# A change to a kernel

A Trainium2 kernel in raw Bass. Each change is traced through the code before it is run; then its result is given, and at the end why.

## The inputs

From the reference program:

~~~python
kernel_name = 'mk_seq_postln_d1_jaxref_r8_26aad3'
_drawn_inputs = setup_inputs
def setup_inputs(seed: int=0):
    np.random.seed(seed)
    _w = jnp.asarray
    def _L0_attn_setup():
        import jax, jax.numpy as jnp
        import numpy as np
        import math
        NUM_HEADS = 8
        D_HEAD = 128
        DEPTH = 1
        LAMBDA_INIT = 0.8 - 0.6 * math.exp(-0.3 * DEPTH)
        EPS = 1e-05
        key = jax.random.key(seed)
        ks = jax.random.split(key, 10)
        B, N, D = (2, 256, 128)
        s = 0.02
        return {'X': jax.random.normal(ks[0], (B, N, D), jnp.float32), 'Wq': jax.random.normal(ks[1], (2 * D_HEAD * NUM_HEADS, D), jnp.float32) * s, 'Wk': jax.random.normal(ks[2], (2 * D_HEAD * NUM_HEADS, D), jnp.float32) * s, 'Wv': jax.random.normal(ks[3], (2 * D_HEAD * NUM_HEADS, D), jnp.float32) * s, 'Wo': jax.random.normal(ks[4], (D, 2 * D_HEAD * NUM_HEADS), jnp.float32) * s, 'lambda_q1': jax.random.normal(ks[5], (NUM_HEADS, D_HEAD), jnp.float32) * 0.1, 'lambda_k1': jax.random.normal(ks[6], (NUM_HEADS, D_HEAD), jnp.float32) * 0.1, 'lambda_q2': jax.random.normal(ks[7], (NUM_HEADS, D_HEAD), jnp.float32) * 0.1, 'lambda_k2': jax.random.normal(ks[8], (NUM_HEADS, D_HEAD), jnp.float32) * 0.1, 'rms_scale': jnp.ones((2 * D_HEAD,), jnp.float32)}
    _L0_attn_in = _L0_attn_setup()
    def _L0_ffn_setup():
        import jax, jax.numpy as jnp
        import numpy as np
        NUM_EXPERTS = 8
        EXPERT_CAPACITY = 2.0
        key = jax.random.key(seed)
        k1, k2, k3, k4 = jax.random.split(key, 4)
        B, T, C, H, E = (4, 512, 128, 512, NUM_EXPERTS)
        x = jax.random.normal(k1, (B, T, C), jnp.float32)
        gate_w = jax.random.normal(k2, (C, E), jnp.float32) * 0.02
        w1 = jax.random.normal(k3, (E, C, H), jnp.float32) * 0.02
        w2 = jax.random.normal(k4, (E, H, C), jnp.float32) * 0.02
        return {'x': x, 'gate_w': gate_w, 'w1': w1, 'w2': w2}
    _L0_ffn_in = _L0_ffn_setup()
    _d = {'L0_attn_X': _L0_attn_in['X'], 'L0_attn_Wq': _L0_attn_in['Wq'], 'L0_attn_Wk': _L0_attn_in['Wk'], 'L0_attn_Wv': _L0_attn_in['Wv'], 'L0_attn_Wo': _L0_attn_in['Wo'], 'L0_attn_lambda_q1': _L0_attn_in['lambda_q1'], 'L0_attn_lambda_k1': _L0_attn_in['lambda_k1'], 'L0_attn_lambda_q2': _L0_attn_in['lambda_q2'], 'L0_attn_lambda_k2': _L0_attn_in['lambda_k2'], 'L0_attn_rms_scale': _L0_attn_in['rms_scale'], 'L0_ffn_gate_w': _L0_ffn_in['gate_w'], 'L0_ffn_w1': _L0_ffn_in['w1'], 'L0_ffn_w2': _L0_ffn_in['w2']}
    _x0 = _d['L0_attn_X']
    _d['L0_attn_X'] = jax.random.normal(jax.random.fold_in(jax.random.key(seed), 1), (2, 1024, 128), dtype=_x0.dtype)
    del _x0
    return _d
def setup_inputs(seed=0):
    import zlib
    import numpy as np
    out = dict(_drawn_inputs(seed))
    spreads = {'L0_attn_rms_scale': (1.0, 0.2)}
    factors = {'L0_attn_lambda_k2': 3.025, 'L0_ffn_gate_w': 5.373, 'L0_ffn_w1': 4.805, 'L0_ffn_w2': 4.739}
    for name, (base, spread) in spreads.items():
        noise = np.random.default_rng([zlib.crc32(name.encode()), seed]).standard_normal(out[name].shape)
        drawn = base * np.exp(spread * noise) if base else spread * noise
        out[name] = jnp.asarray(drawn.astype(out[name].dtype))
    for name, factor in factors.items():
        out[name] = (out[name] * factor).astype(out[name].dtype)
    return out
~~~

## The kernel

This version passes the check below. Parts that the changes do not touch are left out, as marked.

~~~python
import concourse.bass as bass
from concourse import mybir
from contextlib import ExitStack
import math
F32 = mybir.dt.float32
F32R = mybir.dt.float32r
I32 = mybir.dt.int32
BF16 = mybir.dt.bfloat16
ALU = mybir.AluOpType
ACT = mybir.ActivationFunctionType
AX = mybir.AxisListType
def need(eng, sem, value):
# ... lines 13 to 15 left out
def build(nc, X, XT, Wq, Wk, Wv, WvT, WoT, lq1, lk1, lq2, lk2, rms_scale, gate_w, w1, w2, out):
    B, N, D = X.shape
    H, DH = lq1.shape
    DV = 2 * DH
    E = gate_w.shape[1]
    F = w1.shape[2]
    P = 128
    QT = N // P
# ... lines 24 to 26 left out
    BT = H * QT
    GT = 4
    NC = 512
    NCH = N // NC
# ... lines 31 to 40 left out
    JOBS = B * E
    REP = P // E
    LB = REP.bit_length() - 1
    TB = N // REP
# ... lines 45 to 48 left out
    assert LEVELS * LB == 32 and REP == 16 and E * TB == NC and CT == 2 and FT == 4 and NCH == 2
# ... lines 50 to 55 left out
    AB = 4
# ... lines 57 to 61 left out
    G_MEAN = BT + LAG_O - 1
# ... lines 63 to 68 left out
    G_VOTES = [102 + 2 * lv for lv in range(LEVELS)]
    G_TIES, G_LIM, G_OFF, G_TOK = 117, 119, 121, 123
# ... lines 71 to 76 stand in the diff
    def q_count(k, m, c):
        return 4 * k + 2 * c + m + 1
    ctx = ExitStack()
    with ctx:
# ... lines 81 to 86 left out
        xres = sb("xres", [P, B * QT, D])
        xk_hi = sb("xk_hi", [P, B * KT, D], F32R)
        xk_lo = sb("xk_lo", [P, B * KT, D], F32R)
        xt_hi = sb("xt_hi", [P, B * N], F32R)
        xt_lo = sb("xt_lo", [P, B * N], F32R)
        q_hi = sb("q_hi", [P, 2, 2, N], F32R)
        q_lo = sb("q_lo", [P, 2, 2, N], F32R)
        prob = sb("prob", [P, 2, 2, N])
        attn = sb("attn", [P, AB, N])
        at_hi = sb("at_hi", [P, 2, KT, NC], F32R)
        at_lo = sb("at_lo", [P, 2, KT, NC], F32R)
        u_hi = sb("u_hi", [P, NC], F32R)
        u_lo = sb("u_lo", [P, NC], F32R)
# ... lines 100 to 104 left out
        m_hi = sb("m_hi", [P, 2, D], F32R)
# ... lines 106 to 108 left out
        rsum = sb("rsum", [P, B * QT])
        nmean = sb("nmean", [P, B * QT])
# ... lines 111 to 138 left out
        fac_e = sb("fac_e", [P, TILES - END])
        x1 = xres
# ... lines 141 to 148 stand in the diff
        rows = [xg0[:, 0:N], flat[:, 3 * N:4 * N]]
        tie = [xg0[:, N:2 * N], attn[:, 1, :]]
        misc = [xg0[:, N:2 * N], flat[:, N:2 * N]]
        gt, eq, ec, keep, sel, lc = ([misc[b][:, n * TB:(n + 1) * TB] for b in range(B)] for n in range(6))
        vals = [xg0[:, 2 * N:2 * N + TB], flat[:, N + 6 * TB:N + 7 * TB]]
        late = [xg0[:, 0:N], flat[:, 0:N]]
        bd = [late[b][:, 0:E * TB // 2].bitcast(BF16).rearrange("p (e t) -> p e t", t=TB) for b in range(B)]
        sgn = [[late[b][:, (h + 1) * E * TB // 2:(h + 2) * E * TB // 2].bitcast(BF16).rearrange("p (e t) -> p e t", t=TB)
                for h in range(CT)] for b in range(B)]
        acc_2 = attn[:, 1, :].rearrange("p (t d) -> p t d", d=D)
# ... lines 159 to 165 left out
        raws = [a.rearrange("p (w f c) -> p w f c", w=2, f=FT) for a in (raw_a[:, :], *(attn[:, n, :] for n in (0, 2, 3)))]
# ... lines 167 to 169 left out
        u_hi2, u_lo2 = (xk_part(t, 0)[:, 2 * CAP:2 * CAP + NC] for t in (xk_hi, xk_lo))
        yt = [osq[:, n, :] for n in range(2)]
        yr = [a.rearrange("p (k d) -> p k d", d=D)
              for a in (flat[:, N - CAP:N], flat[:, N + 7 * TB:N + 7 * TB + CAP],
                        *(raw_a[:, n * CAP:(n + 1) * CAP] for n in range(4)),
                        *(attn[:, 1, n * CAP:(n + 1) * CAP] for n in range(2)))]
        xg = [a.rearrange("p (e k c) -> p e k c", k=CT, c=XW)
              for a in (xg0[:, :], flat[:, 4 * N - E * CT * XW:4 * N])]
        y_mix = [[t[:, n * CAP:(n + 1) * CAP].rearrange("p (k d) -> p k d", d=D) for t in (u_hi, u_lo)]
                 for n in range(2)]
        sum_t = flat[:, 0:N]
        tok_row = attn[:, 0, :].bitcast(I32)
        one_hot = [[xt_hi[:, 0:N], xt_hi[:, N:2 * N]], [xt_lo[:, 0:N], xt_lo[:, N:2 * N]],
                   *([t[:, 1].rearrange("p k n -> p (k n)")[:, c * N:(c + 1) * N] for c in (2, 3)]
# ... lines 184 to 202 left out
        pr = sb("pr", [P, B, QT, E])
# ... lines 204 to 227 left out
        t_ps = ps("t_ps", [P, NC])
        x_ps = ps("x_ps", [P, NC])
        u_ps = ps("u_ps", [P, NC])
        o_ps = ps("o_ps", [P, NC])
# ... lines 232 to 242 left out
        xt_in = [sem(f"xt_in{n}") for n in range(3)]
        x_in = [sem(f"x_in{b}") for b in range(B)]
        qk_in, vo_in, lam_in_s, rms_in = sem("qk_in"), sem("vo_in"), sem("lam_in_s"), sem("rms_in")
        const_ready, eps_ready, zero_ready = sem("const_ready"), sem("eps_ready"), sem("zero_ready")
        xt_hi_done, xt_split, xk_hi_done, xk_split = (
            sem("xt_hi_done"), sem("xt_split"), sem("xk_hi_done"), sem("xk_split"))
# ... lines 249 to 251 left out
        m_ready, m_hi_done, m_split = sem("m_ready"), sem("m_hi_done"), sem("m_split")
# ... lines 253 to 263 left out
        ln_mean, ln_cent, ln_sq0, ln_sq, ln_ssq0, ln_var, ln_pow, ln_fac, ln_done = (
            sem("ln_mean"), sem("ln_cent"), sem("ln_sq0"), sem("ln_sq"), sem("ln_ssq0"),
            sem("ln_var"), sem("ln_pow"), sem("ln_fac"), sem("ln_done"))
        gate_in, x1t_ready, x1t_copied, gate_ready, gate_step, gate_exp = (
            sem("gate_in"), sem("x1t_ready"), sem("x1t_copied"), sem("gate_ready"), sem("gate_step"), sem("gate_exp"))
# ... lines 269 to 279 left out
        acc_zero, x2_sum, out_done = sem("acc_zero"), sem("x2_sum"), sem("out_done")
        xg_stored, pn_stored = ([sem(f"{n}{b}") for b in range(B)] for n in ("xg_stored", "pn_stored"))
# ... lines 282 to 284 left out
        xg_in = [sem(f"xg_in{q}") for q in range(JOBS)]
# ... lines 286 to 313 left out
        def _(sp):
# ... lines 315 to 319 left out
            def load_qk(k):
                need(sp, m_ready, k)
                sp.dma_start(wq_s[:, :, :], wq_v[k % H]).then_inc(qk_in, 16)
                sp.dma_start(wk_s[:, :, :], wk_v[k % H]).then_inc(qk_in, 16)
            def load_vo(k):
                need(sp, wp_ready, k)
                need(sp, wl_split, k)
                sp.dma_start(wv_s[:, :, :], wv_v[k % H]).then_inc(vo_in, 16)
                sp.dma_start(wvt_s[:, :], wvt_v[k % H]).then_inc(vo_in, 16)
                sp.dma_start(wot_s[:, :, :], wot_v[k % H]).then_inc(vo_in, 16)
            def store_x1(b):
                sp.wait_ge(ln_done, 2 * (b + 1))
                s = slice(b * QT, (b + 1) * QT)
                sp.dma_start(xg_dram[b][:, 0:D].rearrange("(t p) d -> p t d", p=P),
                             x1[:, s, :]).then_inc(xg_stored[b], 16)
                if b == 0:
                    sp.dma_start(acc_dram[0].rearrange("(t p) d -> p t d", p=P),
                                 x1[:, s, :]).then_inc(acc_stored, 16)
            def store_pn(b):
                sp.wait_ge(gate_step, 6 * b + 5)
                with nc.allow_non_contiguous_dma(reason="8 numbers a token, once"):
                    sp.dma_start(xg_dram[b][:, D:XW].rearrange("(t p) e -> p t e", p=P),
                                 pr[:, b]).then_inc(pn_stored[b], 16)
            def store_rows(b):
                sp.wait_ge(rows_copied, 2 * (b + 1))
                sp.dma_start(w_dram[b], rows[b][0:P:REP, :]).then_inc(w_stored, 16)
            def load_vals(b):
                sp.wait_ge(w_stored, 16 * (b + 1))
                sp.dma_start(vals[b], w_dram[b].rearrange("r (j t) -> (r j) t", t=TB)).then_inc(vals_in, 16)
            for n, v in enumerate((lq1, lk1, lq2, lk2)):
                sp.dma_start(lam_in[:, n, :], v).then_inc(lam_in_s, 16)
# ... lines 351 to 357 stand in the diff
            with nc.allow_non_contiguous_dma(reason="256 numbers, once"):
# ... lines 359 to 364 stand in the diff
                         zero[:, :].unsqueeze(1).broadcast_to([P, QT, D])).then_inc(acc_zero, 16)
            for k in range(1, STEPS):
# ... lines 367 to 378 left out
            for e in range(E):
                if 0 < e < RAWS:
                    sp.wait_ge(t_ready, (250, 254, 256)[e - 1])
                if e >= RAWS:
                    sp.wait_ge(w_split, 2 * (e - RAWS + 1))
# ... lines 384 to 388 left out
                sp.dma_start(raws[e % RAWS][:, 0], w1_v[e]).then_inc(w_in[e % RAWS], 16)
                sp.dma_start(raws[e % RAWS][:, 1], w2_v[e]).then_inc(w_in[e % RAWS], 16)
            for n in range(2):
                sp.wait_ge(scattered[n], 16 * CT * E // 2)
            for h in range(2):
                s = slice(h * GT, (h + 1) * GT)
                for n in range(2):
                    dst = x1[:, 0:QT, :] if n == 0 else acc_2
# ... lines 397 to 408 stand in the diff
            pool.memset(ones[:, :], 1.0).then_inc(const_ready, 1)
            pool.memset(neg_half[:, :], -0.5).then_inc(const_ready, 1)
# ... lines 411 to 424 left out
            by_group = grp[:, :].rearrange("p (g j) -> p g j", j=REP)
            pool.wait_ge(topk_const, 4)
            pool.affine_select(out=by_group, in_=by_group, compare_op=ALU.is_ge, fill=0.0, base=0,
                               pattern=[[-REP, E], [0, REP]], channel_multiplier=1).then_inc(topk_const, 1)
            pool.wait_ge(topk_const, 5)
            pool.affine_select(out=by_group, in_=by_group, compare_op=ALU.is_ge, fill=0.0, base=REP - 1,
                               pattern=[[REP, E], [0, REP]], channel_multiplier=-1).then_inc(topk_const, 1)
# ... lines 432 to 438 stand in the diff
                                   ALU.subtract).then_inc(xk_split, 1)
            def ln_factors():
                c = slice(0, QT)
# ... lines 442 to 447 left out
            def ln_pows(n, h):
                c = slice((n % B) * QT + h * GT, (n % B) * QT + (h + 1) * GT)
                pool.wait_ge(ln_var, 2 * n + h)
                pool.tensor_tensor(stat[:, 3, c], stat[:, 1, c], neg_half[:, 0:GT], ALU.pow).then_inc(ln_fac, 1)
            def ln_center(h):
                s = slice(h * GT, (h + 1) * GT)
                pool.wait_ge(ln_mean, 1)
                pool.tensor_tensor(x1[:, s, :], x1[:, s, :], nmean[:, s].unsqueeze(2).broadcast_to([P, GT, D]),
                                   ALU.add).then_inc(ln_cent, 1)
            def ln_end(h):
                s = slice(h * GT, (h + 1) * GT)
                pool.wait_ge(ln_fac, 1)
                pool.tensor_tensor(x1[:, s, :], x1[:, s, :], stat[:, 3, s].unsqueeze(2).broadcast_to([P, GT, D]),
                                   ALU.mult).then_inc(ln_done, 1)
# ... lines 462 to 466 left out
            def factor(t):
# ... lines 468 to 482 left out
                if t % GT == GT - 1:
                    g4 = slice(col - GT + 1, col + 1)
                    pool.wait_ge(s1sq_ready, t + 1)
                    need(pool, var_ready, t + 1 - RING)
                    pool.tensor_tensor(es1[:, g4], s1sq[:, g4], eps_c[:, 0:1].broadcast_to([P, GT]),
# ... lines 488 to 498 left out
            def norm_end(t):
                c, col = slice(t - END, t - END + GT), t % RING
# ... lines 501 to 503 left out
                pool.wait_ge(var_ready, END + (t - END) // GT + 1)
                pool.tensor_tensor(fac_e[:, c], var_e[:, c], neg_half[:, 0:GT], ALU.pow).then_inc(fac_ready, 1)
# ... lines 506 to 513 stand in the diff
                return bass.IndirectOffsetOnAxis(ap=idx[:, q // E, k, q % E:q % E + 1], axis=0)
            def gather_rows(q, k):
# ... lines 516 to 518 left out
                pool.indirect_dma_start(out=xg[b][:, q % E, k, :], out_offset=None, in_=xg_dram[b],
                                        in_offset=where(q, k), bounds_check=N - 1).then_inc(xg_in[q], 16)
# ... lines 521 to 524 left out
            def scatter(q):
# ... lines 526 to 530 left out
                for k in range(CT):
                    pool.indirect_dma_start(out=acc_dram[q % 2], out_offset=where(q, k), in_=yr[q][:, k, :],
                                            in_offset=None, bounds_check=N - 1,
# ... lines 534 to 541 left out
            def w_lower(e):
                pool.wait_ge(w_split, 2 * e)
                for w in range(2):
                    pool.wait_ge(w_hi_done, 2 * e + w + 1)
# ... lines 546 to 553 stand in the diff
                    combine(G - LAG_C)
                if G % QT == AT_WL and G > 0:
                    wl_part(G // QT - 1)
                if G in G_CENT:
                    ln_center(G_CENT.index(G))
                if G == G_FAC:
                    ln_factors()
                if G in G_END:
                    ln_end(G_END.index(G))
# ... lines 563 to 576 left out
            norm_end(END + GT)
            norm_end(END + 2 * GT)
# ... lines 579 to 585 stand in the diff
                w_lower(e)
                if e % 2 == 1:
                    for k in range(CT):
# ... lines 589 to 601 stand in the diff
                    ln_pows(n, h)
        @block.scalar
        def _(act):
            act.wait_ge(lam_sum, 2)
            act.activation(lam_s[:, 2:4], lam_s[:, 0:2], ACT.Exp).then_inc(lam_exp, 1)
            for c in range(NCH):
                act.wait_ge(xt_in[c], 16)
                act.activation(xt_hi[:, c * NC:(c + 1) * NC], xt_raw[0][:, c * NC:(c + 1) * NC],
                               ACT.Copy).then_inc(xt_hi_done, 1)
            def q_round(k, m, c, src):
                act.wait_ge(q_ready, q_count(k, m, c))
                act.activation(q_hi[:, k % 2, m, c * NC:(c + 1) * NC], src, ACT.Copy).then_inc(q_hi_done, 1)
            def ln_squares(n, c):
                j = (n % B) * QT + c
                act.wait_ge(ln_mean, means(n, c))
                act.activation(sq[n][:, c * D:(c + 1) * D], x1[:, j, :], ACT.Square, bias=nmean[:, j:j + 1],
                               accum_out=stat[:, 0, j:j + 1]).then_inc(ln_sq, 1)
            def wh_part(k):
                act.wait_ge(vo_in, 48 * (k + 1))
                need(act, o_ready, QT * (k - 1))
                act.activation(ww_hi[:, k % 2, 0:DV], wvt_s[:, :], ACT.Copy).then_inc(wt_hi_done, 1)
            def at_high(t, half):
                g, c = t // GT, slice((t % GT) * P, (t % GT + 1) * P)
# ... lines 625 to 627 left out
                act.activation(at_hi[:, g % 2, half * GT:(half + 1) * GT, c],
                               t_bank(t, half)[:, :].rearrange("p (k q) -> p k q", q=P),
                               ACT.Copy).then_inc(at_hi_done, 1)
            def exponential(t, m):
# ... lines 632 to 637 left out
                act.activation(prob[:, par, m, :], ring[m][:, :], ACT.Exp, bias=negmax[:, par, m:m + 1],
                               accum_out=sums).then_inc(prob_ready, 1)
            def scale(t):
                par = t % 2
                act.wait_ge(coef_ready, t + 1)
                act.activation(prob[:, par, 1, :], prob[:, par, 1, :], ACT.Copy,
                               scale=coef[:, par:par + 1]).then_inc(scaled_ready, 1)
            def u_high(g):
                act.wait_ge(u_ready, g + 1)
                need(act, o_ready, GT * (g if g < 30 else g - 1))
                act.activation(u_parts(g)[0], (u_ps if g < 31 else o_ps)[:, :], ACT.Copy).then_inc(u_hi_done, 1)
# ... lines 649 to 656 left out
            def x1t_copy(b, h):
                act.wait_ge(x1t_ready, 2 * b + h + 1)
                act.activation(x1t[b][:, h * NC:(h + 1) * NC], half_ps[b][h][:, :], ACT.Copy).then_inc(x1t_copied, 1)
            def gate_exps(b):
                act.wait_ge(gate_step, 6 * b + 2)
# ... lines 662 to 669 stand in the diff
            def signs(b, h):
                act.wait_ge(cum_ready, CT * b + h + 1)
                act.activation(sgn[b][h], cum_ps[b][h][:, :].rearrange("p (e t) -> p e t", t=TB), ACT.Sign,
                               bias=slot_neg[:, h:h + 1]).then_inc(sgn_ready, 1)
            def w_round(e):
                for w in range(2):
                    if w == 0:
                        act.wait_ge(w_in[e], 32)
                    act.activation(w_hi[e][:, w], raws[e][:, w], ACT.Copy).then_inc(w_hi_done, 1)
            def xs_round(q):
                act.wait_ge(xs_ready, q + 1)
                need(act, up_ready, 2 * (q - 1))
                act.activation(xs_hi[q % 2], xs_ps[q % 2], ACT.Copy).then_inc(xs_hi_done, 1)
            def y_scale(y):
# ... lines 684 to 686 left out
                if y == 6:
                    act.wait_ge(hit_ready, LEVELS * B)
                for k in range(CT):
                    act.activation(yr[y][:, k, :], yo_ps[:, k * D:(k + 1) * D], ACT.Copy,
                                   scale=xg[0][:, y, k, D + y:D + y + 1]).then_inc(y_scaled, 1)
            def ffn(n):
                q, half = n // 2, n % 2
                if half == 0 and 0 <= q - 2 < JOBS:
                    act.wait_ge(down_ready, q - 1)
                    need(act, y_ready, q - 3)
                    act.activation(yt[q % 2], dn_ps, ACT.Copy).then_inc(yt_copied, 1)
                if half == 1 and 0 <= q - 2 < E:
                    y_scale(q - 2)
                if n == 2 * E:
                    xs_round(E)
                if half == 0 and q + 1 < JOBS and q + 1 != E:
                    xs_round(q + 1)
                if q < JOBS:
                    f = slice(2 * half, 2 * half + 2)
                    act.wait_ge(up_ready, n + 1)
                    need(act, down_ready, q - 1)
# ... lines 708 to 727 stand in the diff
                    x1t_copy(0, G_XT.index(G - 1))
                if G - 1 in G_ROWS:
                    rows_copy(0, G_ROWS.index(G - 1))
                if G - 1 in G_CUM:
                    signs(0, G_CUM.index(G - 1))
# ... lines 733 to 773 left out
            for c in range(QT):
                ln_squares(1, c)
# ... lines 776 to 781 left out
            for n in range(LAST[LEVELS - 1] + 2):
                ffn(n)
            signs(1, 0)
# ... lines 785 to 793 stand in the diff
                ln_squares(3, c)
        @block.vector
        def _(dve):
            own = grp[:, :].rearrange("p (e j) -> p e j", j=REP)[:, :, 0]
# ... lines 798 to 807 left out
            dve.tensor_scalar(tok_j[:, :], part[:, :], REP - 1, TB.bit_length() - 1, ALU.bitwise_and,
# ... lines 809 to 811 left out
            for lv in range(1, LEVELS):
                dve.tensor_scalar(jtab[:, lv:lv + 1], part[:, :], REP - 1, LB * (LEVELS - 1 - lv), ALU.bitwise_and,
# ... lines 814 to 833 left out
            def q_part(k, m, c, src):
                cols = slice(c * NC, (c + 1) * NC)
                dve.wait_ge(q_hi_done, q_count(k, m, c))
                dve.tensor_tensor(q_lo[:, k % 2, m, cols], src, q_hi[:, k % 2, m, cols].bitcast(F32),
                                  ALU.subtract).then_inc(q_split, 1)
            def xt_lower(n):
                b, c = n // NCH, n % NCH
                cols = slice(n * NC, (n + 1) * NC)
                dve.wait_ge(xt_hi_done, n + 1)
                dve.tensor_tensor(xt_lo[:, cols], xt_raw[b][:, c * NC:(c + 1) * NC], xt_hi[:, cols].bitcast(F32),
                                  ALU.subtract).then_inc(xt_split, 1)
# ... lines 845 to 874 left out
            def wp_parts(k):
                par = k % 2
                dve.wait_ge(wp_ready, k + 1)
                dve.tensor_copy(ww_hi[:, par, DV:WWN], x_ps[:, 0:D]).then_inc(wp_hi_done, 1)
                dve.wait_ge(wp_hi_done, k + 1)
                dve.tensor_tensor(ww_lo[:, par, DV:WWN], x_ps[:, 0:D], ww_hi[:, par, DV:WWN].bitcast(F32),
                                  ALU.subtract).then_inc(wp_split, 1)
            def ln_means(n, m):
                lo, hi = MEANS[n][m]
                c = slice((n % B) * QT + lo, (n % B) * QT + hi)
                if n < B:
                    dve.wait_ge(y_added, BT * (n + 1) - QT + hi)
                else:
                    dve.wait_ge(x2_sum, QT * (n - B) + hi)
                dve.tensor_scalar(nmean[:, c], rsum[:, c], -1.0 / D, None, ALU.mult).then_inc(ln_mean, 1)
# ... lines 890 to 892 left out
            def ln_vars(n, h):
                c = slice((n % B) * QT + h * GT, (n % B) * QT + (h + 1) * GT)
                dve.wait_ge(ln_sq, QT * (n - 1) + (h + 1) * GT)
                dve.tensor_scalar(stat[:, 1, c], stat[:, 0, c], 1.0 / D, EPS, ALU.mult, ALU.add).then_inc(ln_var, 1)
            def ln_end(n, h):
                if n == 1:
                    dve.wait_ge(x1t_ready, 2 + h + 1)
                dve.wait_ge(ln_fac, 2 * n + h)
                for c in range(h * GT, (h + 1) * GT):
# ... lines 902 to 908 stand in the diff
                    dve.scalar_tensor_tensor(out=x1[:, j, :], in0=x1[:, j, :], scalar=1.0, in1=acc_2[:, j, :],
                                             op0=ALU.mult, op1=ALU.add,
                                             accum_out=rsum[:, j:j + 1]).then_inc(x2_sum, 1)
# ... lines 912 to 918 left out
            def mix_tokens():
                dve.wait_ge(idx_ready, CT * B)
# ... lines 921 to 933 left out
            def over_e(a):
                return a.unsqueeze(2).broadcast_to([P, QT, E])
            def x1t_copy(h):
                dve.wait_ge(x1t_ready, 2 + h + 1)
                dve.tensor_copy(x1t[1][:, h * NC:(h + 1) * NC], x1t_ps[1][h][:, :]).then_inc(x1t_copied, 1)
# ... lines 939 to 941 left out
            def gate_max(b):
# ... lines 943 to 946 left out
                else:
                    dve.wait_ge(ln_fac, 3)
                    dve.tensor_tensor(pr[:, 1], lg, over_e(stat[:, 3, QT:2 * QT]), ALU.mult).then_inc(gate_scaled, 1)
                    dve.wait_ge(gate_scaled, 1)
                    lg = pr[:, 1]
                dve.tensor_reduce(pst[:, 0, :], lg, axis=AX.X, op=ALU.max).then_inc(gate_step, 1)
                dve.wait_ge(gate_step, 6 * b + 1)
                dve.tensor_tensor(pr[:, b], lg, over_e(pst[:, 0, :]), ALU.subtract).then_inc(gate_step, 1)
            def gate_norm(b):
                dve.wait_ge(gate_exp, b + 1)
                dve.reduce_sum(pst[:, 1, :], pr[:, b], AX.X).then_inc(gate_step, 1)
                dve.wait_ge(gate_step, 6 * b + 3)
                dve.reciprocal(pst[:, 2, :], pst[:, 1, :]).then_inc(gate_step, 1)
                dve.wait_ge(gate_step, 6 * b + 4)
                dve.tensor_tensor(pr[:, b], pr[:, b], over_e(pst[:, 2, :]), ALU.mult).then_inc(gate_step, 1)
            def gate_rep(b):
                dve.wait_ge(gate_step, 6 * b + 5)
                dve.tensor_copy(pr_rep[b].rearrange("p (t e j) -> p t e j", e=E, j=REP),
                                pr[:, b].unsqueeze(3).broadcast_to([P, QT, E, REP])).then_inc(gate_step, 1)
# ... lines 966 to 1038 left out
            def ties_spread(b):
                dve.tensor_tensor(bd[b], cumg[:, :].unsqueeze(1).broadcast_to([P, E, TB]),
                                  own.unsqueeze(2).broadcast_to([P, E, TB]), ALU.mult).then_inc(bd_ready, 1)
# ... lines 1042 to 1056 left out
            def ffn(n):
                q, half = n // 2, n % 2
                if n == 2 * E:
                    xs_lower(E)
                if half == 0 and q + 1 < JOBS and q + 1 != E:
                    xs_lower(q + 1)
                y = q - 2
                if half == 1 and E <= y < JOBS:
                    dve.wait_ge(y_ready, y + 1)
                    need(dve, mix_done, y - E - 1)
                    hi, lo = y_mix[y % 2]
                    dve.tensor_tensor(hi, yo_ps.rearrange("p (k d) -> p k d", d=D),
                                      xg[1][:, y % E, :, D + y % E:D + y % E + 1].broadcast_to([P, CT, D]),
                                      ALU.mult).then_inc(y_hi_done, 1)
                    dve.wait_ge(y_hi_done, y - E + 1)
                    for k in range(CT):
                        last_y = dve.scalar_tensor_tensor(out=lo[:, k, :], in0=yo_ps[:, k * D:(k + 1) * D],
                                                          scalar=xg[1][:, y % E, k, D + y % E:D + y % E + 1],
                                                          in1=hi[:, k, :].bitcast(F32), op0=ALU.mult, op1=ALU.subtract)
                    last_y.then_inc(y_scaled, 1)
                if q < JOBS:
                    f = slice(2 * half, 2 * half + 2)
                    dve.wait_ge(gelu_ready, n + 1)
                    dve.wait_ge(g_hi_done, n + 1)
                    dve.tensor_tensor(g_lo[q % 2][:, f, :], up_ps[half].rearrange("p (f c) -> p f c", c=CAP),
                                      g_hi[q % 2][:, f, :].bitcast(F32), ALU.subtract).then_inc(g_split, 1)
# ... lines 1083 to 1097 stand in the diff
            for G in range(TILES):
                k, s = (G - 1) // QT, (G - 1) % QT
# ... lines 1100 to 1114 stand in the diff
                    wt_parts(G // QT)
                r = G - LAG_U - 1
# ... lines 1117 to 1130 left out
                if G in M_IDX:
                    indices(0, M_IDX.index(G))
# ... lines 1133 to 1138 stand in the diff
                    gate_max(0)
                if G in G_VOTES:
                    level_step(0, G_VOTES.index(G))
# ... lines 1142 to 1149 left out
                if G == G_MEAN:
                    ln_means(0, 0)
# ... lines 1152 to 1178 left out
            ln_means(1, 0)
            x1t_copy(0)
# ... lines 1181 to 1188 stand in the diff
            gate_norm(1)
            ln_end(1, 0)
            ln_end(1, 1)
            dve.wait_ge(rows_ready, 3)
            dve.tensor_copy(rows[1][:, 0:NC], t_ps[:, :]).then_inc(rows_copied, 1)
            for lv in range(LEVELS):
                level_count(1, lv)
                level_base(1, lv)
                for n in range(LAST[lv - 1] if lv else 0, LAST[lv]):
                    ffn(n)
# ... lines 1199 to 1202 left out
            ffn(last)
# ... lines 1204 to 1209 left out
            ffn(last + 1)
            indices(1, 0)
            indices(1, 1)
            mix_tokens()
            for n in range(last + 2, 2 * JOBS):
# ... lines 1215 to 1235 stand in the diff
                ln_end(3, h)
        @block.tensor
        def _(pe):
# ... lines 1239 to 1248 left out
            def q_product(k, m, c, dst):
                cols = slice(k // H * N + c * NC, k // H * N + (c + 1) * NC)
                three(dst, m_hi[:, m, :], m_lo[:, m, :], xt_hi[:, cols], xt_lo[:, cols]).then_inc(q_ready, 1)
            def scores(t, m, c):
                k, qt = t // QT, t % QT
                b, q = k // H, slice(qt * P, (qt + 1) * P)
# ... lines 1255 to 1258 left out
                cols = slice(b * N + c * NC, b * N + (c + 1) * NC)
                last_s = three(ring[m][:, c * NC:(c + 1) * NC], q_hi[:, k % 2, m, q], q_lo[:, k % 2, m, q],
                               xt_hi[:, cols], xt_lo[:, cols])
                if c == NCH - 1:
# ... lines 1263 to 1280 left out
            def output(t):
                k, g, j = t // QT, t // GT, t % GT
                hi, lo = u_parts(g)
                q = slice(j * P, (j + 1) * P)
# ... lines 1285 to 1290 left out
            def x1_transposes(b, h):
                if b == 0:
                    pe.wait_ge(ln_done, h + 1)
# ... lines 1294 to 1298 left out
            def gate(b, tiles=range(QT)):
                pe.wait_ge(gate_in, 16)
                need(pe, gate_centered, b)
                pe.wait_ge(x1t_copied, 2 * b + tiles[-1] // GT + 1)
                if b == 1:
                    pe.wait_ge(y_added, TILES)
                for j in tiles:
                    last_g = pe.matmul(gate_ps[b][:, j * E:(j + 1) * E], x1t[b][:, j * P:(j + 1) * P], (gate_s, gate_c)[b][:, :],
                                       start=True, stop=True)
                if b == 0:
                    last_g = pe.matmul(gate_sum, ones[:, :], gate_s[:, :], start=True, stop=True)
# ... lines 1310 to 1317 stand in the diff
                last_r.then_inc(rows_ready, 1)
            def votes(b, lv):
# ... lines 1320 to 1337 left out
            def counts(b, h):
                pe.wait_ge(bd_ready, b + 1)
                if b == 1 and h == 1:
                    pe.wait_ge(tok_copied, 2)
                pe.matmul(cum_ps[b][h][:, :], pick[:, h * P:(h + 1) * P], bd[b].rearrange("p e t -> p (e t)"),
# ... lines 1343 to 1352 stand in the diff
                k, s = G // QT, G % QT
                scores(G, 0, 0)
# ... lines 1355 to 1357 left out
                if G == G_GATE:
                    gate(0)
                if G in G_VOTES:
                    votes(0, G_VOTES.index(G))
# ... lines 1362 to 1373 left out
                    transposes(G - LAG_T2, 1)
                if G == 0:
# ... lines 1376 to 1385 stand in the diff
                    context_part(r // GT, r % GT)
                if exists(G - LAG_T1):
# ... lines 1388 to 1391 left out
                if G - 1 in G_XT:
                    pe.wait_ge(x1t_copied, G_XT.index(G - 1) + 1)
                if G - 1 in G_ROWS:
                    pe.wait_ge(rows_copied, G_ROWS.index(G - 1) + 1)
                if s == X_M and k + 1 < STEPS:
                    need(pe, wp_split, k)
                    m_product(k + 1, x_ps)
                if s in X_Q and k + 1 < STEPS:
# ... lines 1400 to 1404 left out
                    if k + 1 == H and not (m or c):
                        pe.wait_ge(xt_split, 2 * NCH)
                    q_product(k + 1, m, c, x_ps[:, :])
                if s == X_WP:
# ... lines 1409 to 1415 left out
                    for m in range(2):
                        last_w = pe.matmul(x_ps[:, 0:D], wv_s[:, m, :], wot_s[:, m, :],
# ... lines 1418 to 1471 left out
            def rows_in(q):
# ... lines 1473 to 1476 left out
                for k in range(CT):
                    last_x = pe.transpose(xs_ps[q % 2][:, k * P:(k + 1) * P], xg[q // E][:, q % E, k, 0:D], ident[:, :])
                last_x.then_inc(xs_ready, 1)
# ... lines 1480 to 1506 left out
            def mix(q):
# ... lines 1508 to 1510 left out
                for h in range(NCH):
                    for k in range(CT):
                        for part in range(2):
                            last_m = pe.matmul(mix_ps[h][:, :], y_mix[m % 2][part][:, k, :],
                                               one_hot[m % HOTS][k][:, h * NC:(h + 1) * NC],
# ... lines 1516 to 1521 left out
            def turn_sums(h):
                pe.wait_ge(sum_copied[h], 1)
                for j in range(GT):
                    last_t = pe.transpose(turn_ps[h][:, j * D:(j + 1) * D],
                                          sum_t[:, h * NC + j * P:h * NC + (j + 1) * P], ident[:, :])
                last_t.then_inc(sum_turned, 1)
            def ffn(n):
                q, half = n // 2, n % 2
                if half == 1 and 0 <= q - 2 < JOBS:
                    rows_out(q - 2)
                if 0 <= n - 3 < 2 * JOBS:
                    down(n - 3)
                if n == 2 * E:
                    rows_in(E)
                if half == 0 and q + 1 < JOBS and q + 1 != E:
                    rows_in(q + 1)
                if q < JOBS:
                    up(n)
# ... lines 1540 to 1547 stand in the diff
            row_transposes(1, 1)
            for lv in range(LEVELS):
                votes(1, lv)
                if lv < LEVELS - 1:
                    for n in range(LAST[lv] + 1, LAST[lv + 1] + 1):
                        ffn(n)
            last = LAST[LEVELS - 1]
            ffn(last + 1)
            limit(1)
            offset(1)
            ffn(last + 2)
# ... lines 1559 to 1561 left out
            for n in range(last + 3, 2 * JOBS + 4):
                ffn(n)
                if n >= 2 * E + 6 and n % 2 == 0:
                    mix(n // 2 - 3)
            mix(JOBS - 1)
# ... lines 1567 to 1592 left out
~~~

## The check

Each version is built for the chip and then run in the instruction-level simulator with its race detector on. The run must end, and the outputs must be finite and agree with the reference within bounds. A version can fail by a data race, a semaphore race, a deadlock, NaN or inf, wrong values, a read of memory that it has not written, or a refusal by the build. The simulator fills memory that was never written with NaN and refuses most reads of bytes that still belong to an earlier tile. The race detector takes semaphore waits and drains, with what follows from them, as order. Queue order serves between TensorE's matmuls and transposes, except in the row-tile case below; on another engine it does not order a compute instruction's write after an earlier compute instruction's read, whatever the distance. It also counts as data races, when nothing orders them, two engines on one PSUM bank and 32-partition quadrant, reads included; two matmuls from different row tiles of one tiling mode into one bank and quadrant; and two Pool instructions in which different Q7 cores both read or both write the same 16 partitions, the cores being counted from each operand's start partition. A wait on an engine's compute instruction covers its earlier compute instructions. Most reads of SBUF or PSUM bytes last written under another tensor's name are refused, padding included.

## Change 1, to the kernel above

~~~diff
--- before.py
+++ after.py
@@ -71,6 +71,7 @@
     G_CUM = (123, 124)
     G_GATHER = 126
     M_NORM, M_REP, M_SCAN, M_CHOOSE, M_PICK, M_SPREAD, M_IDX = 91, 92, 118, 120, 122, 123, (125, 126)
+    G_XTHI, G_XTLO = (20, 28), (24, 32)
     WINDOW = [G_GATE, *G_VOTES, G_LIM, G_OFF, G_TOK]
     MEANS = [[(0, 8)], [(0, 4), (4, 8)], [(0, 4), (4, 8)], [(0, 4), (4, 8)]]
     assert BT == 64 and TILES == 128
@@ -141,8 +142,8 @@
         flat = prob[:, :, :, :].rearrange("p a m n -> p (a m n)")
         def xk_part(t, b):
             return t[:, b * KT:(b + 1) * KT, :].rearrange("p t d -> p (t d)")
-        xt_raw = [prob[:, 0, 0, :], attn[:, 3, :]]
         xg0 = sb("xg0", [P, E * CT * XW])
+        xt_raw = [prob[:, 0, 0, :], xg0[:, 0:N]]
         sq = [xg0[:, 0:N], flat[:, N:2 * N], xk_part(xk_hi, 1), xk_part(xk_lo, 1)]
         x1t = [xg0[:, 0:N], flat[:, 0:N]]
         pr_rep = [xg0[:, N:2 * N], flat[:, 2 * N:3 * N]]
@@ -351,7 +352,6 @@
             load_qk(0)
             for c in range(NCH):
                 sp.dma_start(xt_raw[0][:, c * NC:(c + 1) * NC], XT[0][:, c * NC:(c + 1) * NC]).then_inc(xt_in[c], 16)
-            sp.dma_start(xt_raw[1], XT[1]).then_inc(xt_in[2], 16)
             for b in range(B):
                 sp.dma_start(xres[:, b * QT:(b + 1) * QT, :],
                              X[b].rearrange("(t p) d -> p t d", p=P)).then_inc(x_in[b], 16)
@@ -359,6 +359,7 @@
                 sp.dma_start(rms_raw[:, :], rms_scale.rearrange("(m e) -> e m", e=P)).then_inc(rms_in, 16)
             load_vo(0)
             load_qk(1)
+            sp.dma_start(xt_raw[1], XT[1]).then_inc(xt_in[2], 16)
             sp.dma_start(gate_s[:, :], gate_w).then_inc(gate_in, 16)
             sp.wait_ge(zero_ready, 1)
             sp.dma_start(acc_dram[1].rearrange("(t p) d -> p t d", p=P),
@@ -397,12 +398,13 @@
                     sp.dma_start(dst[:, s, :], acc_dram[n].rearrange("(t p) d -> p t d", p=P)[:, s, :]).then_inc(
                         x2_in[h], 16)
             for b in range(B):
-                for h in range(2):
-                    s = slice(h * GT, (h + 1) * GT)
+                parts = 2 * (b + 1)
+                for h in range(parts):
+                    s = slice(h * QT // parts, (h + 1) * QT // parts)
                     sp.wait_ge(ln_done, 2 * (B + b) + h + 1)
                     sp.dma_start(out[b].rearrange("(t p) d -> p t d", p=P)[:, s, :],
                                  x1[:, b * QT:(b + 1) * QT, :][:, s, :]).then_inc(out_done, 16)
-            sp.wait_ge(out_done, 32 * B)
+            sp.wait_ge(out_done, 16 * (2 + 4))
         @block.gpsimd
         def _(pool):
             pool.memset(ident[:, :], 0.0).then_inc(const_ready, 1)
@@ -432,7 +434,7 @@
             pool.wait_ge(topk_const, 6)
             pool.affine_select(out=tri[:, :], in_=grp[:, :], compare_op=ALU.is_gt, fill=0.0, base=0,
                                pattern=[[1, P]], channel_multiplier=-1).then_inc(topk_const, 1)
-            for b in range(B):
+            def xk_lower(b):
                 pool.wait_ge(xk_hi_done, b + 1)
                 s = slice(b * QT, (b + 1) * QT)
                 pool.tensor_tensor(xk_lo[:, s, :], xres[:, s, :], xk_hi[:, s, :].bitcast(F32),
@@ -506,8 +508,6 @@
             def combine(t):
                 need(pool, t_ready, 2 * (t - AB + 1))
                 pool.wait_ge(scaled_ready, t + 1)
-                if t == 3:
-                    pool.wait_ge(xt_split, 4)
                 pool.tensor_tensor(attn[:, t % AB, :], prob[:, t % 2, 1, :], prob[:, t % 2, 0, :],
                                    ALU.add).then_inc(attn_ready, 1)
             def where(q, k):
@@ -546,8 +546,12 @@
                     pool.tensor_tensor(w_lo[e][:, w], raws[e % RAWS][:, w], w_hi[e][:, w].bitcast(F32),
                                        ALU.subtract).then_inc(w_split, 1)
             for G in range(TILES):
+                if G == 0:
+                    xk_lower(0)
                 if exists(G - LAG_C):
                     factor(G - LAG_C)
+                if G == 1:
+                    xk_lower(1)
                 if exists(G - LAG_O):
                     norm(G - LAG_O)
                 if exists(G - LAG_C):
@@ -579,7 +583,7 @@
             ln_pows(1, 0)
             ln_pows(1, 1)
             gather_rows(4, 1)
-            pool.wait_ge(gate_step, 11)
+            pool.wait_ge(ln_done, 4)
             for e in range(2, E):
                 if e >= RAWS:
                     w_round(e)
@@ -589,13 +593,13 @@
                         gather_rows(5 + (e - 3) // 2, k)
             pool.wait_ge(w_split, 2 * E)
             pool.iota(tok_row, pattern=[[1, N]], base=0, channel_multiplier=0).then_inc(row_ready, 1)
-            for q in range(2):
+            for q in range(3):
                 scatter(q)
             gather_ready(1)
             for q in range(E, JOBS):
                 for k in range(CT):
                     gather_rows(q, k)
-            for q in range(2, E):
+            for q in range(3, E):
                 scatter(q)
             for n in range(B, 2 * B):
                 for h in range(2):
@@ -662,8 +666,10 @@
                 act.activation(pr[:, b], pr[:, b], ACT.Exp).then_inc(gate_exp, 1)
             def gate_rep(b):
                 act.wait_ge(gate_step, 6 * b + 5)
-                act.activation(pr_rep[b].rearrange("p (t e j) -> p t e j", e=E, j=REP),
-                               pr[:, b].unsqueeze(3).broadcast_to([P, QT, E, REP]), ACT.Copy).then_inc(gate_step, 1)
+                for h in range(2):
+                    act.activation(pr_rep[b][:, h * NC:(h + 1) * NC].rearrange("p (t e j) -> p t e j", e=E, j=REP),
+                                   pr[:, b, h * GT:(h + 1) * GT].unsqueeze(3).broadcast_to([P, GT, E, REP]),
+                                   ACT.Copy).then_inc(gate_step, 1)
             def rows_copy(b, h):
                 act.wait_ge(rows_ready, 2 * b + h + 1)
                 act.activation(rows[b][:, h * NC:(h + 1) * NC], half_ps[b][h][:, :], ACT.Copy).then_inc(rows_copied, 1)
@@ -708,20 +714,21 @@
                     act.activation(g_hi[q % 2][:, f, :], up_ps[half].rearrange("p (f c) -> p f c", c=CAP),
                                    ACT.Gelu).then_inc(g_hi_done, 1)
                     act.activation(up_ps[half], up_ps[half], ACT.Gelu).then_inc(gelu_ready, 1)
-            for c in range(NCH):
-                for m in range(2):
-                    q_round(0, m, c, (x_ps, t_ps, u_ps, o_ps)[2 * c + m][:, :])
+            for m in range(2):
+                q_round(0, m, 0, (x_ps, t_ps)[m][:, :])
             for G in range(TILES):
                 k, s = (G - 1) // QT, (G - 1) % QT
-                if G == 1:
-                    for c in range(NCH):
-                        act.wait_ge(xt_in[2], 16)
-                        act.activation(xt_hi[:, N + c * NC:N + (c + 1) * NC], xt_raw[1][:, c * NC:(c + 1) * NC],
-                                       ACT.Copy).then_inc(xt_hi_done, 1)
+                if G in G_XTHI:
+                    c = G_XTHI.index(G)
+                    act.wait_ge(xt_in[2], 16)
+                    act.activation(xt_hi[:, N + c * NC:N + (c + 1) * NC], xt_raw[1][:, c * NC:(c + 1) * NC],
+                                   ACT.Copy).then_inc(xt_hi_done, 1)
                 if exists(G - LAG_T1 - 1):
                     at_high(G - LAG_T1 - 1, 0)
                 if exists(G - LAG_E):
                     exponential(G - LAG_E, 1)
+                if G in (1, 2):
+                    q_round(0, G - 1, 1, (u_ps, o_ps)[G - 1][:, :])
                 if s in X_Q and k + 1 < STEPS and G > 0:
                     q_round(k + 1, *X_Q[s], x_ps[:, :])
                 if G - 1 in G_XT:
@@ -785,9 +792,8 @@
             signs(1, 1)
             for n in range(LAST[LEVELS - 1] + 2, 2 * JOBS + 3):
                 ffn(n)
-                if n == 2 * JOBS:
-                    for c in range(QT):
-                        ln_squares(2, c)
+            for c in range(QT):
+                ln_squares(2, c)
             act.wait_ge(mixed, 1)
             act.activation(sum_t[:, 0:NC], mix_ps[0][:, :], ACT.Copy).then_inc(sum_copied[0], 1)
             for c in range(QT):
@@ -902,7 +908,8 @@
                     j = (n % B) * QT + c
                     last_x = dve.tensor_scalar(x1[:, j, :], x1[:, j, :], nmean[:, j:j + 1], stat[:, 3, j:j + 1],
                                                ALU.add, ALU.mult)
-                last_x.then_inc(ln_done, 1)
+                    if c % GT == GT - 1 or (n == 3 and c % 2 == 1):
+                        last_x.then_inc(ln_done, 1)
             def add_parts(h):
                 dve.wait_ge(x2_in[h], 32)
                 for j in range(h * GT, (h + 1) * GT):
@@ -1083,15 +1090,14 @@
             m_parts(0, ring[1][:, 0:2 * D])
             for n in range(NCH):
                 xt_lower(n)
-            for c in range(NCH):
-                for m in range(2):
-                    q_part(0, m, c, (x_ps, t_ps, u_ps, o_ps)[2 * c + m][:, :])
+            for m in range(2):
+                q_part(0, m, 0, (x_ps, t_ps)[m][:, :])
             dve.wait_ge(lam_ps, 1)
             dve.tensor_copy(neglam[:, :], ring[1][:, NC:NC + H]).then_inc(lam_ready, 1)
             dve.wait_ge(rms_in, 16)
             dve.tensor_scalar(rms_c[:, :], rms_raw[:, :], (1.0 - LAMBDA_INIT) * math.sqrt(DV), None,
                               ALU.mult).then_inc(rms_ready, 1)
-            for b in range(B):
+            def xk_round(b):
                 dve.wait_ge(x_in[b], 16)
                 s = slice(b * QT, (b + 1) * QT)
                 dve.tensor_copy(xk_hi[:, s, :], xres[:, s, :]).then_inc(xk_hi_done, 1)
@@ -1100,15 +1106,16 @@
                 if exists(G - LAG_T1 - 1):
                     at_low(G - LAG_T1 - 1, 0)
                 row_max(G, 0)
+                if G in (1, 2):
+                    q_part(0, G - 1, 1, (u_ps, o_ps)[G - 1][:, :])
                 if s in X_Q and k + 1 < STEPS and G > 0:
                     q_part(k + 1, *X_Q[s], x_ps[:, :])
                 if s == X_M and k + 1 < STEPS:
                     m_parts(k + 1, x_ps[:, 0:2 * D])
                 if s == X_WP and k >= 0:
                     wp_parts(k)
-                if G == 1:
-                    for n in range(NCH, 2 * NCH):
-                        xt_lower(n)
+                if G in G_XTLO:
+                    xt_lower(NCH + G_XTLO.index(G))
                 if G % QT == AT_WOT:
                     if G < QT:
                         dve.wait_ge(rms_ready, 1)
@@ -1133,6 +1140,8 @@
                 if exists(G - LAG_T2):
                     at_low(G - LAG_T2, 1)
                 row_max(G, 1)
+                if G < B:
+                    xk_round(G)
                 if G in WINDOW:
                     dve.wait_ge(fac_ready, G - LAG_O + 1)
                 if G == G_GATE:
@@ -1181,8 +1190,8 @@
             for t in range(124, TILES):
                 add_out(t)
             ln_means(1, 1)
+            ln_vars(1, 0)
             x1t_copy(1)
-            ln_vars(1, 0)
             ln_vars(1, 1)
             xs_lower(0)
             gate_max(1)
@@ -1215,21 +1224,20 @@
                 ffn(n)
                 if 2 * E <= n and n % 2 == 0:
                     one_hots((n - 2 * E) // 2)
-                if n in (2 * JOBS - 3, 2 * JOBS - 1):
-                    h = (n - 2 * JOBS + 3) // 2
-                    add_parts(h)
-                    ln_means(2, h)
             ffn(2 * JOBS + 1)
+            for h in range(2):
+                add_parts(h)
+                ln_means(2, h)
+            ffn(2 * JOBS + 3)
             ln_vars(2, 0)
             ln_vars(2, 1)
-            for h in range(2):
-                ln_end(2, h)
-            ffn(2 * JOBS + 3)
             dve.wait_ge(mixed, 2)
             dve.tensor_copy(sum_t[:, NC:N], mix_ps[1][:, :]).then_inc(sum_copied[1], 1)
             for h in range(2):
                 add_mixed(h)
                 ln_means(3, h)
+            for h in range(2):
+                ln_end(2, h)
             ln_vars(3, 0)
             ln_vars(3, 1)
             for h in range(2):
@@ -1310,8 +1318,7 @@
                 if tiles[-1] == QT - 1:
                     last_g.then_inc(gate_ready, 1)
             def row_transposes(b, h):
-                if h == 0:
-                    pe.wait_ge(gate_step, 6 * (b + 1))
+                pe.wait_ge(gate_step, 6 + 6 * b + b * h)
                 for j in range(GT):
                     last_r = pe.transpose(half_ps[b][h][:, j * P:(j + 1) * P],
                                           pr_rep[b][:, (h * GT + j) * P:(h * GT + j + 1) * P], ident[:, :])
@@ -1343,10 +1350,10 @@
                           start=True, stop=True).then_inc(cum_ready, 1)
             m_product(0, ring[1])
             pe.wait_ge(m_split, 1)
-            for c in range(NCH):
-                pe.wait_ge(xt_split, c + 1)
-                for m in range(2):
-                    q_product(0, m, c, (x_ps, t_ps, u_ps, o_ps)[2 * c + m][:, :])
+            pe.wait_ge(xt_split, 1)
+            for m in range(2):
+                q_product(0, m, 0, (x_ps, t_ps)[m][:, :])
+            pe.wait_ge(xt_split, NCH)
             pe.wait_ge(lam_diag, 1)
             pe.matmul(ring[1][:, NC:NC + H], ones[0:H, :], lam_d[:, :], start=True, stop=True).then_inc(lam_ps, 1)
             for G in range(TILES):
@@ -1376,10 +1383,13 @@
                     pe.wait_ge(lam_ready, 1)
                 scores(G, 1, 0)
                 scores(G, 1, 1)
+                if G == 0:
+                    for m in range(2):
+                        q_product(0, m, 1, (u_ps, o_ps)[m][:, :])
                 r = G - LAG_U
                 if exists(r):
-                    if r == 0:
-                        pe.wait_ge(xk_split, B)
+                    if r % BT == 0:
+                        pe.wait_ge(xk_split, r // BT + 1)
                     if r % GT == 0:
                         pe.wait_ge(at_split, 2 * (r + GT))
                         need(pe, u_split, r // GT)
@@ -1540,8 +1550,8 @@
             x1_transposes(1, 0)
             x1_transposes(1, 1)
             gate(1, range(GT))
+            gate(1, range(GT, QT))
             rows_in(0)
-            gate(1, range(GT, QT))
             ffn(0)
             ffn(1)
             row_transposes(1, 0)
~~~

### Trace

1. The diff in order.
- G_XTHI/G_XTLO give tile indices.
- xt_raw[1] moves from attn[:,3] to xg0[:,0:N], and its DMA moves after load_qk(1).
- Output stores: `parts` is 2 or 4, out_done 96.
- Pool: xk_lower becomes a function called at G=0 and G=1. combine loses its xt_split wait. `gate_step, 11` becomes `ln_done, 4`. Scatters are split at 3 instead of 2.
- ACT: gate_rep in two halves, q_round for c=1 at G=1,2, xt_hi of batch 1 at G=20,28, ln_squares(2) after the ffn loop.
- DVE: ln_end increments, q_part at G=1,2, xt_lower at 24,32, xk_round at G=0,1, ln_vars(1,0) earlier, and a reordered tail.
- PE: row_transposes waits, c=1 query products inside G=0 (u_ps, o_ps), xk_split per batch, rows_in(0) after the gate.

2. xg0 as staging. Is it free early? Its printed views (sq[0], x1t[0], pr_rep[0], rows[0], tie[0], misc[0], vals[0], late[0], xg[0]) belong to normalisation and later. Writer: SP, xt_in[2] += 16. Readers: ACT at G=20 and 28 behind `act.wait_ge(xt_in[2], 16)`, and DVE xt_lower(2), xt_lower(3) at G=24, 32. xt_lower(2) waits xt_hi_done 3, which is two early copies plus the one at G=20; xt_lower(3) waits 4, given at G=28. The next writer, batch-0 squares, follows the first mean at G_MEAN ≥ 64. Pool's ln_center waits `ln_mean, 1`, a DVE increment issued after xt_lower(3), and that wait covers earlier DVE reads. Size: 8*2*136 = 2176 columns, holding 1024. attn[:,3] has no raw data left, so the wait dropped from combine(3) guarded nothing that remains.

3. Who needs batch 1 of xt_hi/xt_lo? The first q_product for k+1 == 8 has `pe.wait_ge(xt_split, 2 * NCH)`, i.e. 4, around tiles 56 to 63; DVE reaches 4 at G=32. Scores for t ≥ 64 come later on PE. SP's moved DMA waits only m_ready 1, through load_qk(1), which comes from the startup product, so no cycle forms.

4. First queries. PE emits (m=0,c=0), (1,0) as q_ready 1, 2, then (0,1), (1,1) inside G=0 as 3, 4. q_count(0,m,1) = 3+m agrees. ACT rounds 3 at G=1 and 4 at G=2; DVE splits in the same order. Tile 0 reads query columns 0:128, which lie in c=0; tile 4 is first to need c=1. Do the scores wait for all four splits? The q_split lines in scores are left out (1255 to 1258). A wait of 4 at tile 0 would block PE before it issues the c=1 products; the printed lines do not show one.

5. Can ACT and DVE block each other at G=1? DVE q_part sits between row_max(G,0) and row_max(G,1); ACT q_round sits after exponential(G-LAG_E,1). The X_Q rounds have exactly these positions and wait alike, so the engine cycle would need exponential(G-LAG_E,1) to need row_max(G,1), which would equally stop every X_Q tile. PE is ahead: its c=1 products precede tile 1.

6. u_ps and o_ps overwrite. Context into u_ps at r=0 waits at_split 2*(0+4) = 8, which DVE reaches only after transposes of tile 3, past G=2. DVE's q_part itself waited on ACT's q_hi_done, so both readers are covered. Output into o_ps follows u_split, later still. m_hi: DVE m_parts(1) follows m_product(1), which PE issues after the c=1 products; queue order serves within TensorE. ring[1] columns NC:NC+H hold lambda until `pe.wait_ge(lam_ready, 1)`, before scores(0,1,0). x_ps and t_ps were split before the loop.

7. xk. DVE xk_round(0) ends G=0 and xk_round(1) ends G=1. Pool waits 1 and 2 in order. PE waits `xk_split, r // BT + 1`: 1 at r=0, 2 at r=64. xres is changed by the residual add, which follows PE output for the same batch and so Pool's read. The batch-1 adds start after r=64, covered by 2.

8. gate_step. Batch 0 totals 6: max 2, norm 3, DVE rep 1 (M_REP is a DVE tile). Batch 1: gate_norm reaches 11, ACT's halves give 12 and 13. PE waits 6+6b+b*h: 6, 6, 12, 13. Each half writes 4*8*16 = 512 columns, the same 512 that the four transposes of that h read. Pool's new ln_done 4 needs both Pool ends and both DVE ends of n=1, which DVE issues after gate_norm(1), so it implies 11. These ends need x1t_ready 3, 4 and ln_fac 2, 3, all produced before Pool stops. No loop.

9. rows_in(0) after gate(1, tiles 4..7). The gate waits x1t_copied 4, from DVE x1t_copy(1), issued after ln_vars(1,0), which waits ln_sq 4 from ACT squares of ready means. xs_lower(0), needing rows_in(0), comes afterwards on DVE. Acyclic.

10. Scatter(2) before gather_ready(1): it needs y_scale(2) at ACT ffn(9), hence gathers up to 5. Pool issued 5, 6, 7 in the e loop. First need of q=8 is n=16. No cycle. The waits of scatter (526 to 530) are left out; its accumulate ordering is not visible.

11. Tail. DVE add_parts waits x2_in, which needs the scatters of q<8 only; y_scale(7) is at n=19. ACT finishes ffn(34), then ln_squares(2) reads with ln_mean; ln_vars(2,·) waits ln_sq 12, 16. DVE ffn(35) waits y_ready 16, which PE gives after ACT's yt copy in ffn(34). mixed follows. ln_end(2) waits ln_fac 4, 5; Pool's counts are 1, then 2,3, 4,5, 6,7. Delaying ln_end(2) until after add_mixed touches different x1 columns. sq[2] is scratch in xk_hi batch 1.

12. ln_done: 4 after n=1, then 5, 6 for n=2 (c=3, 7), then 7, 8, 9, 10 for n=3 (c=1,3,5,7; c=3 increments once). SP waits 5, 6 and then 7 to 10. Pieces are four tiles, then two. Six stores make 96.

13. Weighing. No printed line gives a race, a miscount or a missing writer. The riskiest new access is PE's c=1 product in u_ps/o_ps during G=0; its overwrite is closed by `pe.wait_ge(at_split, 2 * (r + GT))`. Residual risk is a hidden q_split wait at tile 0, a deadlock if it asks for four. The forecast is a pass.

Verdict before the run: it passes the check (chance of passing: 77 in 100).

### Result

The version passed the check. It also gave the right result on a Trainium2 chip.

## Why change 1 passed

A near version failed with a data race:

~~~text
RaceCondition: Single-core race (core 0)
WRITE(m_hi) without proper synchronization with prior op READ(m_hi) which is PE instruction #40, but this WRITE is only synchronized with PE instructions through #32.
Prior Instruction I-8141 :  PE Matmult out=[dt.float32@o_ps_set:[[512, 128], [1, 512]]] in=[dt.float32r@xt_lo_set+512:[[2048, 128], [1, 512]], dt.float32r@m_hi_set+128:[[256, 128], [1, 128]]] start_tensor_calc=False stop_tensor_calc=False tile_size=(128, 128) tile_position=(0, 0) 
[cut]
~~~

From that version to this one:

~~~diff
--- before.py
+++ after.py
@@ -1384,6 +1384,7 @@
                 scores(G, 1, 0)
                 scores(G, 1, 1)
-                if G < 2:
-                    q_product(0, G, 1, (u_ps, o_ps)[G][:, :])
+                if G == 0:
+                    for m in range(2):
+                        q_product(0, m, 1, (u_ps, o_ps)[m][:, :])
                 r = G - LAG_U
                 if exists(r):
~~~

The tightest place is the reuse of `m_hi` for step 1. PE issues `q_product(0, m, 1, ...)` inside tile 0, behind `if G == 0: for m in range(2)`. `m_product(k + 1, x_ps)` stands later in the same loop body, under `if s == X_M`. DVE's `m_parts(k + 1, x_ps[:, 0:2 * D])` reads that product, so it must wait for it; its body, with the wait, is left out. By the checker's stated rule, a wait on an engine's compute instruction also covers its earlier compute instructions, so a wait on `m_product(1)` covers both late query products.

The near version used `if G < 2: q_product(0, G, 1, ...)`, which moved the m=1 product to tile 1. The message names exactly that read: output `o_ps`, `xt_lo_set+512` (c=1) and `m_hi_set+128` (m=1). It is PE #40, while the `m_hi` write is synchronized only through #32. The second access is cut from the message; it is likely the `m_hi` write of `m_parts(1)`. The value of `X_M` is left out. Tile 0 fits, since a later `m_product(1)` would follow the tile-1 read and cover it.

The deciding rule is the check's rule on waits, applied to issue order in the code. The pass on the chip belongs to this version; the near version has no chip run shown.

The trace in hindsight. The forecast was right. Step 6 decided it: it puts `m_parts(1)` after `m_product(1)`, "which PE issues after the c=1 products", the very order the near version lost. Step 13 ranked the `u_ps`/`o_ps` overwrite as riskiest, whereas the near run failed on `m_hi`.

Steps 4 and 13 rested on the left-out waits in `scores`; the pass settles that no blocking wait for four splits stands at tile 0. Step 6 closes `x_ps` and `t_ps` with "were split before the loop", which is DVE's order; what holds PE back from them is the printed `pe.wait_ge(lam_ready, 1)`, since DVE issues the `neglam` copy that gives `lam_ready` after those splits. Step 5 argued by likeness to the `X_Q` tiles, and step 10 left scatter's unseen waits open. The pass shows neither one hangs or races in the simulator.

To carry over. When a matmul is moved later into a software-pipelined loop, find the next write of its stationary operand, and check that the matmul whose completion that write waits for is still issued after the moved one.
